# A change to a kernel

A Trainium2 kernel in raw Bass. Each change is traced through the code before it is run; then its result is given, and at the end why.

## The inputs

The reference program's inputs, by name, type and shape:

~~~text
x: float32 [16, 56, 512]
ctx_4096: float32 [16, 1500, 512]
L0_xattn_Wq: float32 [512, 512]
L0_xattn_bq: float32 [512]
L0_xattn_Wk: float32 [512, 512]
L0_xattn_bk: float32 [512]
L0_ffn_gate_w: float32 [16, 512]
L0_ffn_bias: float32 [16]
L0_ffn_Wg: float32 [16, 256, 512]
L0_ffn_Wu: float32 [16, 256, 512]
L0_ffn_Wd: float32 [16, 512, 256]
L0_ffn_Sg: float32 [256, 512]
L0_ffn_Su: float32 [256, 512]
L0_ffn_Sd: float32 [512, 256]
~~~

## The kernel

This version passes the check below. Parts that the changes do not touch are left out, as marked.

~~~python
import concourse.bass as bass
from concourse import mybir
from contextlib import ExitStack
import numpy as np
BATCH, TEXT, DIM = 16, 56, 512
CTX = 1500
EXPERTS, INNER, TOPK = 16, 256, 4
P = 128
KD = DIM // P
KI = INNER // P
PAIRS = BATCH // 2
HALF = P // 2
PAIR_TOKENS = 2 * TEXT
TOKENS = BATCH * TEXT
ROW_TILE = 125
ROW_TILES = CTX // ROW_TILE
SHIFT = P - ROW_TILE
GROUPS = 3
PER_GROUP = ROW_TILES // GROUPS
CHUNKS = 3
CHUNK = CTX // CHUNKS
SCALE = float(DIM) ** -0.5
EPS = 1e-5
REGION = 1024
TILES_MAX = -(-TOKENS // P)
DUMP = EXPERTS * REGION
WFREE = KD * 2 * INNER + KI * DIM
UP = KD * 2 * INNER
ROW = DIM + EXPERTS
SETS = 3
THIRDS = 3
THIRD = WFREE // THIRDS
LISTS = EXPERTS * TILES_MAX
TILES = 48
TABLES = 8
SHARED = TOKENS // P
T_TURNS, T_COL, T_EXPERT, T_PIECES, T_TURN, T_FIRST, T_LOAD, T_HALF = (i * TILES for i in range(TABLES))
C_ID, C_TRI, C_IOTA, C_REGION = 0, P, 2 * P, 2 * P + EXPERTS
C_VALID = C_REGION + EXPERTS
C_DUMP = C_VALID + 1
C_STEP = C_DUMP + TOPK
C_TOK = C_STEP + 1
C_THR = C_TOK + 1
C_ALL = C_THR + TILES_MAX
class Chain:
    def __init__(self, eng, sem):
        self.eng, self.sem, self.base, self.n = eng, sem, 0, 0
    def mark(self, ins):
        ins.then_inc(self.sem, 1)
        self.n += 1
    def link(self, ins):
        self.mark(ins)
        self.eng.wait_ge(self.sem, self.base + self.n)
    def body(self, start, i, per):
        self.base, self.n = start + i * per, 0
    def now(self):
        return self.base + self.n
def moe_attention_kernel(nc, x, ctx, ctx_t, wq, bq, wk, bk, gate_t, gate_b, experts, shared,
# ... lines 59 to 62 left out
    ALU, ACT, AX = mybir.AluOpType, mybir.ActivationFunctionType, mybir.AxisListType
    h_rows = nc.dram_tensor("h_rows", [TOKENS + P, ROW], fp32, kind="Internal").ap()
# ... lines 65 to 68 left out
    with es:
        def sb(name, shape, dt=fp32):
            return es.enter_context(nc.sbuf_tensor(name, shape, dt))
        def sem(name):
            return es.enter_context(nc.semaphore(name))
        def before(name, shape, later):
            with nc.sbuf_tensor(name, shape, fp32) as first:
                pass
            left = int(np.prod(shape[1:]))
            seconds = []
            for part, n, dt in later:
                seconds.append(sb(part, [P, n], dt))
                left -= n
            assert left >= 0
            if left:
                sb(f"{name}_rest", [P, left])
            return first, seconds
        with nc.sbuf_tensor("ctx_rows", [P, GROUPS, 2, PER_GROUP * DIM], fp32) as ctx_rows:
            with nc.sbuf_tensor("ctx_cols", [P, KD * 2 * CTX], fp32) as ctx_cols:
                with nc.sbuf_tensor("w_qk", [P, 2 * KD * DIM], fp32) as w_qk:
                    pass
                with nc.sbuf_tensor("w_qk_rest", [P, 2 * KD * DIM - WFREE], fp32):
                    with nc.sbuf_tensor("shared_hi", [P, WFREE], f32r) as shared_hi:
                        pass
        w_hi = sb("w_hi", [P, SETS * WFREE], f32r)
        w_lo = sb("w_lo", [P, SETS * WFREE], f32r)
        w_raw = sb("w_raw", [P, SETS * WFREE])
        sb("w_rest", [P, GROUPS * 2 * PER_GROUP * DIM + 2 * KD * CTX + 2 * KD * DIM - 3 * SETS * WFREE])
        xs = sb("xs", [P, PAIRS, DIM])
        w_fold = sb("w_fold", [P, KD, DIM])
        fold_cols = sb("fold_cols", [P, KD + 1])
        c_row = sb("c_row", [P, DIM])
        with nc.sbuf_tensor("shared_raw", [P, WFREE], fp32) as shared_raw:
# ... lines 102 to 174 left out
        behind = sb("behind", [P, 1])
        upto = sb("upto", [P, 1])
        dump_row = sb("dump_row", [P, 1])
        above = sb("above", [P, EXPERTS, TILES_MAX])
        n_tiles = sb("n_tiles", [P, EXPERTS])
        active = sb("active", [P, EXPERTS])
        tiles_upto = sb("tiles_upto", [P, EXPERTS])
        tiles_below = sb("tiles_below", [P, EXPERTS])
        turns_upto = sb("turns_upto", [P, EXPERTS])
        turns_below = sb("turns_below", [P, EXPERTS])
        over = sb("over", [P, EXPERTS])
        over_n = sb("over_n", [P, EXPERTS])
        over_on = sb("over_on", [P, EXPERTS])
        begun = sb("begun", [P, EXPERTS])
        begun_n = sb("begun_n", [P, EXPERTS])
        is_turn = sb("is_turn", [P, EXPERTS])
        is_turn_e = sb("is_turn_e", [P, EXPERTS])
        first_t = sb("first_t", [P, 1])
        end_t = sb("end_t", [P, 1])
        expert_t = sb("expert_t", [P, 1])
        col_t = sb("col_t", [P, 1])
        turn_t = sb("turn_t", [P, 1])
        size_t = sb("size_t", [P, 1])
        done_t = sb("done_t", [P, 1])
        share_t = sb("share_t", [P, THIRDS])
        ready_t = sb("ready_t", [P, THIRDS])
        thirds_t = sb("thirds_t", [P, 1])
        all_thirds = sb("all_thirds", [P, 1])
        all_turns = sb("all_turns", [P, 1])
        last_turn = sb("last_turn", [P, 1])
        is_first = sb("is_first", [P, 1])
        odd_t = sb("odd_t", [P, 1])
        halves = sb("halves", [P, TILES // 2])
        half_at = sb("half_at", [P, TILES // 2])
        none16 = sb("none16", [P, EXPERTS])
        tables = sb("tables", [P, TABLES])
        plan = sb("plan", [1, TABLES * TILES], i32)
        take_at = [sb(f"take_at{i}", [P, 1], i32) for i in range(2)]
        add_at = [sb(f"add_at{i}", [P, 1], i32) for i in range(2)]
        taken = [sb(f"taken{i}", [P, ROW]) for i in range(2)]
        taken_w = sb("taken_w", [P, 2])
        taken_hi = sb("taken_hi", [P, KD, P], f32r)
        taken_lo = sb("taken_lo", [P, KD, P], f32r)
        ident = cst[:, C_ID:C_ID + P]
        iota16 = cst[:, C_IOTA:C_IOTA + EXPERTS]
        valid = cst[:, C_VALID:C_VALID + 1]
        scores = es.enter_context(nc.psum_tensor("scores", [P, CHUNKS, 512], fp32))
        b3, b4, b5, b6, b7 = (es.enter_context(nc.psum_tensor(n, [P, 512], fp32))
# ... lines 223 to 244 left out
        raw_loaded, raw_ready, hi_ready, lo_ready = (sem(n) for n in ("raw_loaded", "raw_ready", "hi_ready", "lo_ready"))
        gathered, added, shared_taken = ([sem(f"{n}{i}") for i in range(2)] for n in ("gathered", "added", "shared_taken"))
        take_named, add_named = sem("take_named"), sem("add_named")
        tt_ready, taken_hi_ready, taken_lo_ready, w_ready = (sem(n) for n in ("tt_ready", "taken_hi_ready",
                                                                              "taken_lo_ready", "w_ready"))
        gu_ready, half_ready, gated_ready, z_rows_ready = (sem(n) for n in ("gu_ready", "half_ready", "gated_ready",
                                                                           "z_rows_ready"))
        zt_ready, zt_hi_ready, zt_lo_ready = sem("zt_ready"), sem("zt_hi_ready"), sem("zt_lo_ready")
        yt_ready, ysb_ready = sem("yt_ready"), sem("ysb_ready")
        folded_half = sem("folded_half")
        waited = sem("waited")
        dve_step, pool_step = sem("dve_step"), sem("pool_step")
        block = es.enter_context(nc.Block())
        def settle(eng):
            eng.sem_inc(waited, 1)
        def pair_of(turn):
            return (turn + PAIRS - 1) % PAIRS
        def load_x(eng, turn):
            for b in range(2):
                at = pair_of(turn) if isinstance(turn, int) else turn - 1
                done = x0_loaded if isinstance(turn, int) and turn == 0 else x_loaded
                eng.dma_start(xs[HALF * b:HALF * b + TEXT, bass.ds(turn, 1), :], x_v[b][:, bass.ds(at, 1), :]
                              ).then_inc(done, 16)
        def skip_of(turn):
            return SHIFT if isinstance(turn, int) and turn == 0 else 0
        def rows_in(turn):
            return ROW_TILE + skip_of(turn)
# ... lines 272 to 276 left out
        def entry(eng, table, at, most):
            return eng.value_load(plan[0:1, bass.ds(at + table, 1)], min_val=0, max_val=most)
        def inner_pairs(eng):
            return eng.value_load(plan[0:1, T_HALF:T_HALF + 1], min_val=TOKENS * TOPK // P // 2 - 2, max_val=TILES // 2 - 2)
# ... lines 281 to 283 left out
        def _(sp):
# ... lines 285 to 289 left out
            def load_cols(r, k):
                sp.dma_start(ctx_cols[:, k * 2 * CTX:(k + 1) * 2 * CTX],
                             ctx_t[bass.ds(r, 1), k, :, :].rearrange("a p n -> (a p) n")).then_inc(cols_loaded[k], 16)
            def load_rows(r, g, skip=0):
                for b in range(2):
                    rows = ctx_flat[bass.ds(r * (2 * CTX) + (b * CTX - skip * ROW_TILES), P * ROW_TILES), :]
                    sp.dma_start(ctx_rows[:, g, b, :],
                                 rows.rearrange("(p g c) d -> g p (c d)", g=GROUPS, c=PER_GROUP)[g]
                                 ).then_inc(rows_loaded[g], 16)
# ... lines 299 to 306 left out
            def reload_cols(r):
                for k in range(KD):
                    sp.wait_ge(cols_used, r * KD + (k + 1))
                    load_cols(r, k)
            def reload_rows(r):
                for g in range(GROUPS):
                    sp.wait_ge(rows_used, r * GROUPS + (g + 1))
                    load_rows(r, g)
# ... lines 315 to 319 left out
            def load_raw(k):
                e = entry(sp, T_LOAD, k, EXPERTS - 1)
                at = k % SETS * WFREE if isinstance(k, int) else sp.snap(k % SETS * WFREE, min_val=0,
                                                                        max_val=(SETS - 1) * WFREE)
                sp.dma_start(w_raw[:, bass.ds(at, WFREE)],
                             experts[bass.ds(e, 1), :, :].rearrange("a p n -> (a p) n")).then_inc(raw_loaded, 16)
                sp.wait_ge(raw_loaded, (k + 1) * 16)
                sp.sem_inc(raw_ready, THIRDS)
            for t in range(SHARED):
                if t == 0:
                    sp.wait_ge(h_stored, (PAIRS - 1) * 32 + 16)
                if t > 1:
                    sp.wait_ge(tt_ready, t - 1)
                if t == SHARED - 1:
                    sp.wait_ge(h_stored, PAIRS * 32 + 16)
# ... lines 335 to 341 left out
            n_turns = sp.value_load(plan[0:1, T_TURNS:T_TURNS + 1], min_val=TOPK, max_val=EXPERTS)
            with sp.Fori(SETS, n_turns) as k:
                sp.wait_ge(lo_ready, (k - (SETS - 1)) * THIRDS)
                settle(sp)
                load_raw(k)
        @block.gpsimd
        def _(pool):
            nc.gpsimd.memset(neg_half[:], -0.5).then_inc(pool_step, 1)
            nc.gpsimd.memset(zero_rows[:], 0.0).then_inc(init_ready, 1)
            pool.wait_ge(pool_step, 1)
            pool.wait_ge(init_ready, 1)
            for i in range(2):
                pool.dma_start(out[TOKENS + i * HALF:TOKENS + (i + 1) * HALF, :], zero_rows[0:HALF, 0:DIM]
                               ).then_inc(added[i], 16)
            def power(i):
                pool.wait_ge(var_ready, i + 1)
                nc.gpsimd.tensor_tensor(rstd[:], var_eps[:], neg_half[:], ALU.pow).then_inc(rstd_ready, 1)
            power(0)
            power(1)
            with pool.Fori(1, PAIRS - 1) as p:
                power(p * 2)
                power(p * 2 + 1)
            power(2 * PAIRS - 2)
            def add_shared(t):
                pool.wait_ge(ysb_ready, t + 1)
                nc.gpsimd.indirect_dma_start(
                    out[:, :], bass.IndirectOffsetOnAxis(ap=shared_at[:, t:t + 1], axis=0),
                    y_sb[:, t % 2 * DIM:(t % 2 + 1) * DIM], None, compute_op=ALU.add).then_inc(added[t % 2], 16)
            def gather(t, i):
                pool.wait_ge(take_named, t - (SHARED - 1))
                settle(pool)
                nc.gpsimd.indirect_dma_start(
                    taken[i][:, :], None, h_rows[:, :], bass.IndirectOffsetOnAxis(ap=take_at[i][:, 0:1], axis=0)
                    ).then_inc(gathered[i], 16)
            def add(t, i):
                first = entry(pool, T_FIRST, t - SHARED, TILES + SHARED)
                pool.wait_ge(added[0], pool.snap((first + 1) // 2 * 16 + 16, min_val=16, max_val=16 * TILES))
                settle(pool)
                pool.wait_ge(added[1], pool.snap(first // 2 * 16 + 16, min_val=16, max_val=16 * TILES))
                settle(pool)
                pool.wait_ge(add_named, t - (SHARED - 2))
                settle(pool)
                pool.wait_ge(ysb_ready, t + 1)
                settle(pool)
                nc.gpsimd.indirect_dma_start(
                    out[:, :], bass.IndirectOffsetOnAxis(ap=add_at[i][:, 0:1], axis=0), y_sb[:, i * DIM:(i + 1) * DIM],
                    None, compute_op=ALU.add).then_inc(added[i], 16)
            pool.wait_ge(shared_named, 1)
            power(2 * PAIRS - 1)
            pool.wait_ge(acc_stored, 2 * 32)
            add_shared(0)
            add_shared(1)
            add_shared(2)
            add_shared(3)
            pool.wait_ge(init_stored, 16)
            pool.wait_ge(h_stored, PAIRS * 32 + 16)
            pool.wait_ge(plan_ready, 1)
            n_inner = inner_pairs(pool)
            gather(SHARED, 1)
            gather(SHARED + 1, 0)
# ... lines 402 to 406 left out
            add_shared(6)
            with pool.Fori(0, n_inner - 1) as pair:
                for k in range(2):
                    t = pair * 2 + (SHARED + k)
# ... lines 411 to 416 left out
            for i in range(2):
                pool.wait_ge(added[i], n_inner * 16 + 48 + (SHARED + 1 - i) // 2 * 16)
        @block.tensor
        def _(pe):
            def transposes(bank, src):
                for k in range(KD):
                    last = nc.tensor.transpose(bank[:, k * P:(k + 1) * P], src[:, k * P:(k + 1) * P], ident)
                return last
            def x_transpose(p, bank):
                pe.wait_ge(xn_ready, p + 1)
                transposes(bank, xn).then_inc(xt_ready, 1)
# ... lines 428 to 444 left out
            def fold_c():
                for k in range(KD):
                    last = nc.tensor.matmul(b3[:, :], bk_sb[:, k:k + 1].to_broadcast([P, P]), wq_sb[:, k, :],
                                            start=(k == 0), stop=(k == KD - 1))
                last.then_inc(fold_ready, 1)
            def project(p):
                pe.wait_ge(xnt_ready, p + 1)
                for m in range(KD):
                    for k in range(KD):
                        last = nc.tensor.matmul(b7[:, m * P:(m + 1) * P], w_fold[:, k, m * P:(m + 1) * P],
                                                xn_t[:, k, :], start=(k == 0), stop=(k == KD - 1))
                last.then_inc(g_ready, 1)
# ... lines 457 to 469 left out
            def transpose_probs(p, g):
                bank = (b4, b5)[g % 2]
                if g == 0:
                    pe.wait_ge(probs_ready, p + 1)
                if g == 2:
                    pe.wait_ge(ptt_ready, p * GROUPS + 1)
                for c in range(PER_GROUP):
                    at, n = (g * PER_GROUP + c) * P + SHIFT - skip_of(p), rows_in(p)
                    last = nc.tensor.transpose(bank[0:n, c * P:(c + 1) * P], probs[:, at:at + n], ident)
                last.then_inc(pt_ready, 1)
            def attend(p, g):
                pe.wait_ge(ptt_ready, p * GROUPS + (g + 1))
                pe.wait_ge(rows_loaded[g], (p + 1) * 32)
                for c in range(PER_GROUP):
                    for b in range(2):
                        at = (g * PER_GROUP + c) * P + HALF * b
                        first, end = g + c == 0, g * PER_GROUP + c == ROW_TILES - 1
                        last = nc.tensor.matmul(b3[HALF * b:HALF * (b + 1), :],
                                                probs_t[0:rows_in(p), at:at + HALF],
                                                ctx_rows[0:rows_in(p), g, b, c * DIM:(c + 1) * DIM],
                                                start=first, stop=end)
                last.then_inc(rows_used, 1)
            def h_transpose(r, bank):
                pe.wait_ge(h_ready, r + 1)
                transposes(bank, h).then_inc(ht_ready, 1)
            def gate(r, bank):
                pe.wait_ge(htt_ready, r + 1)
                for k in range(KD):
                    last = nc.tensor.matmul(bank[:, 0:EXPERTS], h_t_now[:, k, :], gate_sb[:, k, :],
                                            start=(k == 0), stop=(k == KD - 1))
                last.then_inc(gate_ready, 1)
            def ranks(r):
                pe.wait_ge(mask_ready, r + 1)
                nc.tensor.matmul(scores[:, 0, 0:EXPERTS], tri[:], mask[:], start=True, stop=True)
                nc.tensor.matmul(scores[:, 0, EXPERTS:2 * EXPERTS], ones[:], mask[:], start=True, stop=True
                                 ).then_inc(rank_ready, 1)
            def fill_lists(r):
                pe.wait_ge(spread_ready, r + 1)
                for e in range(EXPERTS):
                    at = 2 * EXPERTS + e * 2 * TILES_MAX
                    last = nc.tensor.matmul(scores[:, 0, at:at + 2 * TILES_MAX], spread[:, e, :],
                                            named[:, e, :, :].rearrange("p j c -> p (j c)"), start=True, stop=True)
                last.then_inc(lists_ready, 1)
            def lay_tables():
                pe.wait_ge(tables_ready, 1)
                for i in range(TABLES):
                    last = nc.tensor.matmul(scores[0:1, 2, i * TILES:(i + 1) * TILES], tables[:, i:i + 1],
                                            ident[:, 0:TILES], start=True, stop=True)
                last.then_inc(table_rows_ready, 1)
# ... lines 519 to 570 left out
            def taken_transpose(t, i):
                pe.wait_ge(gathered[i], (t - SHARED) // 2 * 16 + 16)
                settle(pe)
                transposes(b4, taken[i]).then_inc(tt_ready, 1)
            def shared_transpose(t):
                pe.wait_ge(shared_taken[t % 2], t // 2 * 16 + 16)
                transposes(b4, taken[t % 2]).then_inc(tt_ready, 1)
            def part(bank, a, w, at, k, n, start=False, stop=False):
                return nc.tensor.matmul(bank, a[:, k, :], w[:, bass.ds(at + k * n, n)], start=start, stop=stop)
            def up_hi(t, i, hi, lo, at):
                pe.wait_ge(taken_hi_ready, t + 1)
                settle(pe)
                for k in range(KD):
                    part(tile_banks[i][:, :], taken_hi, hi, at, k, 2 * INNER, start=(k == 0))
                    part(tile_banks[i][:, :], taken_hi, lo, at, k, 2 * INNER)
            def up_lo(t, i, hi, at):
                pe.wait_ge(taken_lo_ready, t + 1)
                settle(pe)
                for k in range(KD):
                    last = part(tile_banks[i][:, :], taken_lo, hi, at, k, 2 * INNER, stop=(k == KD - 1))
                last.then_inc(gu_ready, 1)
            def z_transpose(t):
                pe.wait_ge(z_rows_ready, t + 1)
                settle(pe)
                for i in range(KI):
                    last = nc.tensor.transpose(b5[:, i * P:(i + 1) * P], z_rows[:, i * P:(i + 1) * P], ident)
                last.then_inc(zt_ready, 1)
# ... lines 598 to 611 left out
            def turn_of(t):
                turn = entry(pe, T_TURN, t - SHARED, EXPERTS - 1)
                return turn, pe.snap(turn % SETS * WFREE, min_val=0, max_val=(SETS - 1) * WFREE)
            def split_turn(turn):
                pe.wait_ge(lo_ready, turn * THIRDS + THIRDS)
                settle(pe)
            pe.wait_ge(ptt_ready, PAIRS * GROUPS)
            shared_transpose(0)
            attend(last_pair, 2)
            pe.wait_ge(rank_read, last_pair)
            pe.wait_ge(shared_lo_ready, THIRDS)
            up_hi(0, 0, shared_hi, shared_lo, 0)
            up_lo(0, 0, shared_hi, 0)
# ... lines 625 to 677 left out
            def held(register):
                return pe.snap(register, min_val=0, max_val=(SETS - 1) * WFREE)
# ... lines 680 to 698 left out
        def _(act):
            def copy_x_t(p, bank):
                act.wait_ge(xt_ready, p + 1)
                nc.scalar.copy(xn_t[:].rearrange("p k n -> p (k n)"), bank[:, :]).then_inc(xnt_ready, 1)
            def softmax(p):
                act.wait_ge(bias_ready, p + 1)
                nc.scalar.activation(probs_of_rows, scores[:, :, 0:CHUNK].rearrange("p n (c q) -> p n c q", q=ROW_TILE),
                                     ACT.Exp, bias=exp_bias[:], scale=SCALE, accum_out=row_sum[:]
                                     ).then_inc(probs_ready, 1)
            def copy_probs_t(p):
                for g in range(GROUPS):
                    act.wait_ge(pt_ready, p * GROUPS + (g + 1))
                    nc.scalar.copy(probs_t[0:rows_in(p), g * PER_GROUP * P:(g + 1) * PER_GROUP * P],
                                   (b4, b5)[g % 2][0:rows_in(p), :]).then_inc(ptt_ready, 1)
            def copy_h_t(r, bank):
                act.wait_ge(ht_ready, r + 2)
                nc.scalar.copy(h_t_now[:].rearrange("p k n -> p (k n)"), bank[:, :]).then_inc(htt_ready, 1)
            def store_h(r):
                act.wait_ge(weights_ready, r + 1)
                settle(act)
                for b in range(2):
                    at = r * PAIR_TOKENS + b * TEXT
                    if not isinstance(r, int):
                        at = act.snap(at, min_val=0, max_val=TOKENS - TEXT)
                    act.dma_start(h_rows[bass.ds(at, TEXT), :],
                                  h[HALF * b:HALF * b + TEXT, :]).then_inc(h_stored, 16)
            def gate_exp(r, bank):
                act.wait_ge(gate_ready, r + 1)
                nc.scalar.activation(g_exp[:], bank[:, 0:EXPERTS], ACT.Exp, scale=-1.0).then_inc(gexp_ready, 1)
            def store_acc(first, n):
                act.wait_ge(x1_ready, first + n)
                at = pair_of(first)
                for b in range(2):
                    act.dma_start(out_v[b][:, at:at + n, :], xs[HALF * b:HALF * b + TEXT, first:first + n, :]
                                  ).then_inc(acc_stored, 16)
# ... lines 734 to 767 left out
            def third_hi(at):
                nc.scalar.copy(w_hi[:, bass.ds(at, THIRD)], w_raw[:, bass.ds(at, THIRD)]).then_inc(hi_ready, 1)
            def thirds_hi(n):
                act.wait_ge(raw_ready, n + 1)
                settle(act)
                third_hi(act.snap(n % (SETS * THIRDS) * THIRD, min_val=0, max_val=(SETS * THIRDS - 1) * THIRD))
            def taken_to_hi(t):
                act.wait_ge(tt_ready, t + 1)
                settle(act)
                nc.scalar.copy(taken_hi[:].rearrange("p k n -> p (k n)"), b4[:, :]).then_inc(taken_hi_ready, 1)
            def half(t, i):
                act.wait_ge(gu_ready, t + 1)
                settle(act)
                nc.scalar.activation(half_tanh[:], tile_banks[i][:, 0:INNER], ACT.Tanh, scale=0.5).then_inc(half_ready, 1)
            def z_to_hi(t):
                act.wait_ge(zt_ready, t + 1)
                settle(act)
                nc.scalar.copy(zt_hi_cols[:], b5[:, 0:INNER]).then_inc(zt_hi_ready, 1)
            def keep_y(t, i):
                act.wait_ge(yt_ready, t + 1)
                settle(act)
                act.wait_ge(added[i], t // 2 * 16 + 16)
                settle(act)
                nc.scalar.copy(y_sb[:, i * DIM:(i + 1) * DIM], y_banks[i]).then_inc(ysb_ready, 1)
            def name_add(t, i):
                col = entry(act, T_COL, t - SHARED, LISTS + EXPERTS - 1)
                nc.scalar.copy(add_at[i][:], list_to[:, bass.ds(col, 1)]).then_inc(add_named, 1)
            done = act.alloc_register("act_thirds")
            act.reg_mov(done, THIRDS)
            def more_thirds(t):
                upto = entry(act, T_PIECES, t - SHARED, THIRDS * EXPERTS)
                with act.If_lt(done, upto):
                    act.wait_ge(yt_ready, t - 1)
                    settle(act)
                    with act.Fori(act.snap(done, min_val=0, max_val=THIRDS * EXPERTS), upto) as n:
                        thirds_hi(n)
                    act.reg_mov(done, upto)
# ... lines 805 to 831 left out
            act.wait_ge(rows_used, GROUPS * PAIRS)
            act.wait_ge(raw_ready, THIRDS)
            third_hi(0)
            z_to_hi(5)
# ... lines 836 to 842 left out
            def step(t, i):
                z_to_hi(t - 1)
                half(t, i)
                taken_to_hi(t + 1)
                keep_y(t - 2, i)
                if not isinstance(t, int):
                    name_add(t - 2, i)
                more_thirds(t + 1)
# ... lines 851 to 867 left out
        def _(dve):
            ch = Chain(dve, dve_step)
            def normalise(i, src, dst, done):
                settle(dve)
                ch.link(nc.vector.bn_stats(stats[:], src))
                settle(dve)
                ch.link(nc.vector.bn_aggr(mean_var[:], stats[:]))
                nc.vector.tensor_scalar_add(var_eps[:], mean_var[:, 1:2], EPS).then_inc(var_ready, 1)
                dve.wait_ge(rstd_ready, i + 1)
                nc.vector.tensor_scalar(dst, src, mean_var[:, 0:1], rstd[:], ALU.subtract, ALU.mult
                                        ).then_inc(done, 1)
            def pair_x(p):
                return xs[:, bass.ds(p, 1), :].rearrange("p a n -> p (a n)")
            def norm_x(p, i):
                if isinstance(p, int) and p == 0:
                    dve.wait_ge(pad_loaded, 32)
                    dve.wait_ge(x0_loaded, 32)
                else:
                    dve.wait_ge(x_loaded, p * 32)
                    dve.wait_ge(xt_ready, p)
                normalise(i, pair_x(p), xn[:, :], xn_ready)
            def finish_attention(r, i):
                dve.wait_ge(probs_ready, r + 1)
                ch.link(nc.vector.reciprocal(row_inv[:], row_sum[:]))
                dve.wait_ge(rows_used, (r + 1) * GROUPS)
                nc.vector.scalar_tensor_tensor(pair_x(r), b3[:, :], row_inv[:], pair_x(r), ALU.mult, ALU.add
                                               ).then_inc(x1_ready, 1)
                dve.wait_ge(x1_ready, r + 1)
                dve.wait_ge(h_stored, r * 32 + 16)
                dve.wait_ge(ht_ready, r + 1)
                normalise(i, pair_x(r), h[:, 0:DIM], h_ready)
            def score_max(p):
                dve.wait_ge(cols_used, (p + 1) * KD)
                ch.link(nc.vector.reduce_max(row_max[:], scores[:, :, 0:CHUNK], axis=AX.XY))
                ch.link(nc.vector.tensor_scalar(max_c[:], row_max[:], c_sb[:], -SCALE, ALU.add, ALU.mult))
                nc.vector.scalar_tensor_tensor(exp_bias[:], c_sb[:], SCALE, max_c[:], ALU.mult, ALU.add
                                               ).then_inc(bias_ready, 1)
            def add_g_bias(p):
                dve.wait_ge(g_ready, p + 1)
                nc.vector.tensor_tensor(g_t[:], b7[:, :].rearrange("p (k n) -> p k n", k=KD),
                                        fold_cols[:, 0:KD].unsqueeze(2).to_broadcast([P, KD, P]), ALU.add
                                        ).then_inc(gt_ready, 1)
            def row_bias(p):
                dve.wait_ge(xn_ready, p + 1)
                ch.link(nc.vector.scalar_tensor_tensor(c_products[:], xn[:], 1.0,
                                                       c_row[:], ALU.mult, ALU.mult, accum_out=c_sum[:]))
                ch.link(nc.vector.tensor_tensor(c_sb[:], c_sum[:], fold_cols[:, KD:], ALU.add))
            def pick(r):
# ... lines 916 to 927 left out
                ch.link(nc.vector.reduce_sum(picked[:], onehot[:].rearrange("p k e -> p e k"), axis=AX.X))
                nc.vector.tensor_scalar(mask[:], picked[:], valid, None, ALU.mult).then_inc(mask_ready, 1)
            def weigh(r):
                ch.link(nc.vector.reduce_sum(w_sum[:], top[:, 0:TOPK], axis=AX.X))
                ch.link(nc.vector.tensor_scalar_add(w_inv[:], w_sum[:], 1e-20))
                ch.link(nc.vector.reciprocal(w_sum[:], w_inv[:]))
                ch.link(nc.vector.tensor_scalar(w_half[:], top[:, 0:TOPK], w_sum[:], 0.5, ALU.mult, ALU.mult))
                ch.link(nc.vector.tensor_tensor(weighted[:], onehot[:],
                                                w_half[:].unsqueeze(2).to_broadcast([P, TOPK, EXPERTS]), ALU.mult))
                nc.vector.reduce_sum(h[:, DIM:ROW], weighted[:].rearrange("p k e -> p e k"), axis=AX.X
                                     ).then_inc(weights_ready, 1)
# ... lines 939 to 951 left out
            def enter(r):
                for c in range(2):
                    ch.mark(nc.vector.tensor_scalar(named[:, :, :, c], in_tile[:],
                                                    token_parts[:, bass.ds(r, 1), c:c + 1].rearrange("p a c -> p (a c)"),
                                                    None, ALU.mult))
                nc.vector.tensor_tensor(spread[:], place_b[:].unsqueeze(2).to_broadcast([P, EXPERTS, P]),
                                        iota_b[:].unsqueeze(1).to_broadcast([P, EXPERTS, P]), ALU.is_equal
                                        ).then_inc(spread_ready, 1)
            def take_lists(r):
                dve.wait_ge(lists_ready, r + 1)
                ch.mark(nc.vector.tensor_tensor(lists[:].rearrange("p l c -> p (l c)"), lists[:].rearrange("p l c -> p (l c)"),
                                                scores[:, 0, 2 * EXPERTS:2 * EXPERTS + 2 * LISTS], ALU.add))
                dve.wait_ge(dve_step, ch.now())
                dve.sem_inc(rank_read, 1)
# ... lines 966 to 970 left out
            ch.mark(nc.vector.scalar_tensor_tensor(
                iota128[:].rearrange("p (a b) -> p a b", b=EXPERTS),
                iota16[:, 0:P // EXPERTS].unsqueeze(2).to_broadcast([P, P // EXPERTS, EXPERTS]), float(EXPERTS),
                iota16.unsqueeze(1).to_broadcast([P, P // EXPERTS, EXPERTS]), ALU.mult, ALU.add))
            nc.vector.memset(none16[:], 0.0)
            ch.mark(nc.vector.reduce_sum(behind[:], cst[:, C_TRI:C_TRI + P], axis=AX.X))
            for i in range(PAIRS):
                ch.link(nc.vector.tensor_scalar_add(token[:, i:i + 1], cst[:, C_TOK:C_TOK + 1],
                                                    float(i * PAIR_TOKENS)))
            ch.link(nc.vector.tensor_scalar(half_at[:], iota128[:, 0:TILES // 2], 2.0, 4.0, ALU.mult, ALU.add))
            ch.mark(nc.vector.tensor_scalar_add(iota_b[:], iota128[:], 1.0))
            ch.mark(nc.vector.tensor_scalar(upto[:], behind[:], -1.0, float(P - 1), ALU.mult, ALU.add))
            ch.link(nc.vector.tensor_scalar_add(dump_row[:], behind[:], float(TOKENS + P)))
            ch.link(nc.vector.tensor_scalar(early[:], upto[:], float(PAIR_TOKENS), float(TOKENS), ALU.is_lt, ALU.mult))
            ch.link(nc.vector.tensor_scalar(shared_place[:], cst[:, C_THR:C_ALL], upto[:], -float(PAIR_TOKENS), ALU.add,
                                            ALU.add))
            ch.link(nc.vector.tensor_tensor(shared_place[:, 0:1], shared_place[:, 0:1], early[:], ALU.add))
            nc.vector.tensor_copy(shared_at[:], shared_place[:]).then_inc(shared_named, 1)
            for rows in (list_at, list_to):
                ch.mark(nc.vector.tensor_scalar(rows[:, LISTS:], dump_row[:].to_broadcast([P, EXPERTS]), -float(P), None,
                                                ALU.add))
            wide = [P, PAIRS, TILES_MAX]
            ch.link(nc.vector.tensor_tensor(token_over[:], token[:].unsqueeze(2).to_broadcast(wide),
                                            cst[:, C_THR:C_ALL].unsqueeze(1).to_broadcast(wide), ALU.is_ge))
            ch.link(nc.vector.reduce_sum(token_parts[:, :, 0], token_over[:], axis=AX.X))
            ch.link(nc.vector.scalar_tensor_tensor(token_parts[:, :, 1], token_parts[:, :, 0], -float(P), token[:],
                                                   ALU.mult, ALU.add))
            ch.mark(nc.vector.tensor_scalar_add(token_parts[:, :, 1], token_parts[:, :, 1], float(P)))
            ch.link(nc.vector.memset(probs_slots[:, :, :, 0:SHIFT], 0.0))
            norm_x(0, 0)
# ... lines 1001 to 1016 left out
            def body(p):
                finish_attention(p - 1, p * 2)
                if not isinstance(p, int):
                    norm_x(p + 1, p * 2 + 1)
                score_max(p)
                pick(p - 1)
                weigh(p - 1)
                if not isinstance(p, int):
                    add_g_bias(p + 1)
                    row_bias(p + 1)
            dve.wait_ge(shared_loaded, 16)
            for n in range(THIRDS):
                dve.wait_ge(shared_hi_ready, n + 1)
                nc.vector.tensor_tensor(shared_lo[:, n * THIRD:(n + 1) * THIRD], shared_raw[:, n * THIRD:(n + 1) * THIRD],
                                        shared_hi[:, n * THIRD:(n + 1) * THIRD], ALU.subtract
                                        ).then_inc(shared_lo_ready, 1)
            start, per = ch.now(), 32
# ... lines 1034 to 1040 left out
            def list_rows():
                ch.link(nc.vector.tensor_scalar(empty[:], lists[:, :, 0], 0.5, None, ALU.is_lt))
                ch.mark(nc.vector.tensor_scalar(fill[:], empty[:], dump_row[:], -float(P), ALU.mult, ALU.add))
                ch.link(nc.vector.scalar_tensor_tensor(raw_at[:], lists[:, :, 0], float(P), lists[:, :, 1], ALU.mult, ALU.add))
                ch.mark(nc.vector.tensor_tensor(list_at[:, 0:LISTS], raw_at[:], fill[:], ALU.add))
                ch.link(nc.vector.tensor_tensor(place_at[:], raw_at[:], fill[:], ALU.add))
                ch.link(nc.vector.tensor_scalar(wrapped[:], place_at[:], float(PAIR_TOKENS), float(TOKENS), ALU.is_lt, ALU.mult))
                ch.link(nc.vector.scalar_tensor_tensor(wrapped[:], empty[:], float(PAIR_TOKENS), wrapped[:], ALU.mult, ALU.add))
                ch.mark(nc.vector.scalar_tensor_tensor(list_to[:, 0:LISTS], place_at[:], -float(PAIR_TOKENS), wrapped[:], ALU.add,
                                                       ALU.add))
                dve.wait_ge(dve_step, ch.now())
                dve.sem_inc(list_named, 1)
            def count_tiles():
                wide = [P, EXPERTS, TILES_MAX]
                ch.link(nc.vector.tensor_tensor(above[:], base[:].unsqueeze(2).to_broadcast(wide),
                                                cst[:, C_THR:C_ALL].unsqueeze(1).to_broadcast(wide), ALU.is_gt))
                ch.link(nc.vector.reduce_sum(n_tiles[:], above[:], axis=AX.X))
                ch.mark(nc.vector.tensor_scalar_min(active[:], n_tiles[:], 1.0))
                ch.link(nc.vector.tensor_tensor_scan(tiles_upto[:], none16[:], n_tiles[:], 0.0, ALU.add, ALU.add))
                ch.mark(nc.vector.tensor_tensor(tiles_below[:], tiles_upto[:], n_tiles[:], ALU.subtract))
                ch.link(nc.vector.tensor_tensor_scan(turns_upto[:], none16[:], active[:], 0.0, ALU.add, ALU.add))
                ch.link(nc.vector.tensor_tensor(turns_below[:], turns_upto[:], active[:], ALU.subtract))
            def find_turns():
                ch.mark(nc.vector.tensor_scalar(over[:], tiles_upto[:], upto[:], None, ALU.is_le))
                ch.mark(nc.vector.tensor_scalar(begun[:], tiles_below[:], upto[:], None, ALU.is_le))
                ch.link(nc.vector.tensor_scalar(is_turn[:], turns_below[:], upto[:], None, ALU.is_equal))
                ch.mark(nc.vector.reduce_sum(expert_t[:], over[:], axis=AX.X))
                ch.mark(nc.vector.tensor_tensor(over_n[:], over[:], n_tiles[:], ALU.mult))
                ch.mark(nc.vector.tensor_tensor(over_on[:], over[:], active[:], ALU.mult))
                ch.mark(nc.vector.tensor_tensor(begun_n[:], begun[:], n_tiles[:], ALU.mult))
                ch.link(nc.vector.tensor_tensor(is_turn_e[:], is_turn[:], active[:], ALU.mult))
                ch.mark(nc.vector.reduce_sum(first_t[:], over_n[:], axis=AX.X))
                ch.mark(nc.vector.reduce_sum(turn_t[:], over_on[:], axis=AX.X))
                ch.mark(nc.vector.reduce_sum(end_t[:], begun_n[:], axis=AX.X))
                ch.mark(nc.vector.reduce_sum(all_turns[:], active[:], axis=AX.X))
            def fill_tables():
                ch.link(nc.vector.tensor_tensor(is_turn_e[:], is_turn_e[:], iota16, ALU.mult))
                ch.mark(nc.vector.scalar_tensor_tensor(col_t[:], expert_t[:], float(TILES_MAX), upto[:], ALU.mult, ALU.add))
                ch.mark(nc.vector.tensor_tensor(size_t[:], end_t[:], first_t[:], ALU.subtract))
                ch.mark(nc.vector.tensor_tensor(done_t[:], upto[:], first_t[:], ALU.subtract))
                ch.mark(nc.vector.tensor_scalar_add(last_turn[:], all_turns[:], -1.0))
                ch.mark(nc.vector.tensor_scalar(all_thirds[:], all_turns[:], float(THIRDS), None, ALU.mult))
                ch.mark(nc.vector.tensor_tensor(is_first[:], first_t[:], upto[:], ALU.is_equal))
                ch.link(nc.vector.tensor_scalar(halves[:], half_at[:], tiles_upto[:, EXPERTS - 1:EXPERTS], None, ALU.is_lt))
                ch.mark(nc.vector.tensor_scalar(share_t[:], iota16[:, 1:1 + THIRDS], size_t[:], 1.0 / THIRDS, ALU.mult, ALU.mult))
                ch.mark(nc.vector.tensor_scalar_add(done_t[:], done_t[:], 1.25))
                ch.mark(nc.vector.tensor_tensor(tables[:, 1:2], col_t[:], first_t[:], ALU.subtract))
                ch.mark(nc.vector.tensor_scalar_min(tables[:, 2:3], expert_t[:], float(EXPERTS - 1)))
                ch.mark(nc.vector.tensor_tensor(tables[:, 4:5], turn_t[:], last_turn[:], ALU.min))
                ch.mark(nc.vector.scalar_tensor_tensor(tables[:, 5:6], first_t[:], float(SHARED), is_first[:], ALU.add, ALU.mult))
                ch.mark(nc.vector.reduce_sum(tables[:, 6:7], is_turn_e[:], axis=AX.X))
                ch.mark(nc.vector.reduce_sum(tables[:, 7:8], halves[:], axis=AX.X))
                ch.link(nc.vector.tensor_copy(tables[:, 0:1], all_turns[:]))
                ch.link(nc.vector.tensor_scalar(ready_t[:], share_t[:], done_t[:], None, ALU.is_le))
                ch.link(nc.vector.reduce_sum(thirds_t[:], ready_t[:], axis=AX.X))
                ch.link(nc.vector.scalar_tensor_tensor(thirds_t[:], turn_t[:], float(THIRDS), thirds_t[:], ALU.mult, ALU.add))
                ch.link(nc.vector.tensor_scalar_add(thirds_t[:], thirds_t[:], float(THIRDS)))
                ch.mark(nc.vector.tensor_tensor(tables[:, 3:4], thirds_t[:], all_thirds[:], ALU.min))
                dve.wait_ge(dve_step, ch.now())
                dve.sem_inc(tables_ready, 1)
            def third_lo(at):
                nc.vector.tensor_tensor(w_lo[:, bass.ds(at, THIRD)], w_raw[:, bass.ds(at, THIRD)],
                                        w_hi[:, bass.ds(at, THIRD)], ALU.subtract).then_inc(lo_ready, 1)
            done = dve.alloc_register("dve_thirds")
            dve.reg_mov(done, THIRDS)
            def more_thirds(t):
                upto_t = entry(dve, T_PIECES, t - SHARED, THIRDS * EXPERTS)
                with dve.If_lt(done, upto_t):
                    with dve.Fori(dve.snap(done, min_val=0, max_val=THIRDS * EXPERTS), upto_t) as n:
                        dve.wait_ge(hi_ready, n + 1)
                        settle(dve)
                        third_lo(dve.snap(n % (SETS * THIRDS) * THIRD, min_val=0, max_val=(SETS * THIRDS - 1) * THIRD))
                    dve.reg_mov(done, upto_t)
            def taken_to_lo(t):
                dve.wait_ge(taken_hi_ready, t + 1)
                settle(dve)
                nc.vector.tensor_tensor(taken_lo[:].rearrange("p k n -> p (k n)"), b4[:, :],
                                        taken_hi[:].rearrange("p k n -> p (k n)"), ALU.subtract
                                        ).then_inc(taken_lo_ready, 1)
            def name_take(t, i):
                col = entry(dve, T_COL, t - SHARED, LISTS + EXPERTS - 1)
                nc.vector.tensor_copy(take_at[i][:], list_at[:, bass.ds(col, 1)]).then_inc(take_named, 1)
            def take_weight(t, i):
                e = entry(dve, T_EXPERT, t - SHARED, EXPERTS - 1)
                nc.vector.tensor_copy(taken_w[:, i:i + 1], taken[i][:, bass.ds(e + DIM, 1)]).then_inc(w_ready, 1)
            def z_to_lo(t):
                dve.wait_ge(zt_hi_ready, t + 1)
                settle(dve)
                nc.vector.tensor_tensor(zt_lo_cols[:], b5[:, 0:INNER], zt_hi_cols[:], ALU.subtract
                                        ).then_inc(zt_lo_ready, 1)
            def silu_rows(t, i):
                gate_rows(t, i)
                dve.wait_ge(w_ready, t - (SHARED - 1))
                settle(dve)
                dve.wait_ge(gated_ready, t + 1)
                settle(dve)
                nc.vector.scalar_tensor_tensor(z_rows[:], gated_rows[:], taken_w[:, i:i + 1], tile_banks[i][:, INNER:], ALU.mult,
                                               ALU.mult).then_inc(z_rows_ready, 1)
            def shared_silu(t):
                gate_rows(t, t % 2)
                dve.wait_ge(gated_ready, t + 1)
                nc.vector.scalar_tensor_tensor(z_rows[:], gated_rows[:], 0.5, tile_banks[t % 2][:, INNER:], ALU.mult,
                                               ALU.mult).then_inc(z_rows_ready, 1)
            def gate_rows(t, i):
                dve.wait_ge(half_ready, t + 1)
                settle(dve)
                nc.vector.scalar_tensor_tensor(gated_rows[:], half_tanh[:], 1.0, tile_banks[i][:, 0:INNER], ALU.add,
                                               ALU.mult).then_inc(gated_ready, 1)
# ... lines 1149 to 1153 left out
            take_lists(last_pair - 1)
            taken_to_lo(0)
            finish_attention(last_pair, 2 * PAIRS - 1)
            shared_silu(0)
            taken_to_lo(1)
            z_to_lo(0)
            shared_silu(1)
            taken_to_lo(2)
            pick(last_pair)
            weigh(last_pair)
            z_to_lo(1)
            rank_rows(last_pair)
            shared_silu(2)
            taken_to_lo(3)
            z_to_lo(2)
            count_tiles()
            find_turns()
            shared_silu(3)
            taken_to_lo(4)
            fill_tables()
            z_to_lo(3)
# ... lines 1175 to 1177 left out
            shared_silu(4)
            taken_to_lo(5)
            z_to_lo(4)
            take_lists(last_pair)
            list_rows()
            dve.wait_ge(plan_ready, 1)
            name_take(SHARED, 1)
            shared_silu(5)
            taken_to_lo(6)
            name_take(SHARED + 1, 0)
            dve.wait_ge(hi_ready, 1)
            third_lo(0)
            z_to_lo(5)
            dve.wait_ge(hi_ready, 2)
            third_lo(THIRD)
            shared_silu(6)
            dve.wait_ge(hi_ready, THIRDS)
            third_lo(2 * THIRD)
            n_inner = inner_pairs(dve)
            taken_to_lo(SHARED)
            take_weight(SHARED, 1)
            name_take(SHARED + 2, 1)
            def step(t, i):
                z_to_lo(t - 1)
                silu_rows(t, i)
                taken_to_lo(t + 1)
                take_weight(t + 1, 1 - i)
                name_take(t + 3, 1 - i)
                more_thirds(t + 1)
            more_thirds(SHARED)
            step(SHARED, 1)
            with dve.Fori(0, n_inner + 1) as pair:
                for k in range(2):
                    step(pair * 2 + (SHARED + 1 + k), k)
            t = n_inner * 2 + (SHARED + 3)
            z_to_lo(t - 1)
            silu_rows(t, 0)
            z_to_lo(t)
def _constants():
    q = np.arange(P)
    c = np.zeros((P, C_ALL), np.float32)
    c[:, C_ID:C_ID + P] = np.eye(P)
    c[:, C_TRI:C_TRI + P] = q[:, None] < q[None, :]
    c[:, C_IOTA:C_IOTA + EXPERTS] = np.arange(EXPERTS)
    c[:, C_REGION:C_REGION + EXPERTS] = np.arange(EXPERTS) * REGION
    real = (q % HALF) < TEXT
# ... lines 1224 to 1229 left out
    lists = np.zeros((P, DUMP // P, 2), np.int32)
    lists[:, :, 0] = TOKENS + np.arange(DUMP // P)[None, :] % P
    return c, lists.reshape(P, -1), np.zeros((HALF - TEXT, PAIRS, DIM), np.float32)
def kernel(**inputs):
# ... lines 1234 to 1238 left out
    def split(w):
        return w.reshape(KD, P, -1).transpose(1, 0, 2)
    def expert(wg, wu, wd):
        gu = np.stack([wg.swapaxes(-1, -2), wu.swapaxes(-1, -2)], -2)
        lead = gu.shape[:-3]
        gu = np.moveaxis(gu.reshape(*lead, KD, P, 2 * INNER), -3, -2).reshape(*lead, P, -1)
        dn = wd.swapaxes(-1, -2).reshape(*lead, KI, P, DIM)
        dn = np.moveaxis(dn, -3, -2).reshape(*lead, P, -1)
        return np.concatenate([gu, dn], -1)
# ... lines 1248 to 1259 left out
    for name, v in arrays.items():
        v = np.ascontiguousarray(v)
        ins[f"in_{name}"] = v
        aps[name] = nc.dram_tensor(f"in_{name}", v.shape, mybir.dt.from_np(v.dtype), kind="ExternalInput").ap()
    out = nc.dram_tensor("out_0", [TOKENS + P, DIM], mybir.dt.float32, kind="ExternalOutput").ap()
# ... lines 1265 to 1270 left out
~~~

## The check

Each version is built for the chip and then run in the instruction-level simulator with its race detector on. The run must end, and the outputs must be finite and agree with the reference within bounds. A version can fail by a data race, a semaphore race, a deadlock, NaN or inf, wrong values, a read of memory that it has not written, or a refusal by the build. The simulator fills memory that was never written with NaN and refuses most reads of bytes that still belong to an earlier tile.

## Change 1, to the kernel above

~~~diff
--- before.py
+++ after.py
@@ -194,11 +194,12 @@
         expert_t = sb("expert_t", [P, 1])
         col_t = sb("col_t", [P, 1])
         turn_t = sb("turn_t", [P, 1])
-        size_t = sb("size_t", [P, 1])
-        done_t = sb("done_t", [P, 1])
-        share_t = sb("share_t", [P, THIRDS])
-        ready_t = sb("ready_t", [P, THIRDS])
-        thirds_t = sb("thirds_t", [P, 1])
+        is_last = sb("is_last", [P, 1])
+        per_tile = sb("per_tile", [P, 1])
+        rate_t = sb("rate_t", [P, 1])
+        line_t = sb("line_t", [P, 1])
+        need_t = sb("need_t", [P, 1])
+        most_t = sb("most_t", [P, 1])
         all_thirds = sb("all_thirds", [P, 1])
         all_turns = sb("all_turns", [P, 1])
         last_turn = sb("last_turn", [P, 1])
@@ -369,6 +370,8 @@
                     y_sb[:, t % 2 * DIM:(t % 2 + 1) * DIM], None, compute_op=ALU.add).then_inc(added[t % 2], 16)
             def gather(t, i):
                 pool.wait_ge(take_named, t - (SHARED - 1))
+                settle(pool)
+                pool.wait_ge(tt_ready, t - 1)
                 settle(pool)
                 nc.gpsimd.indirect_dma_start(
                     taken[i][:, :], None, h_rows[:, :], bass.IndirectOffsetOnAxis(ap=take_at[i][:, 0:1], axis=0)
@@ -1076,14 +1079,16 @@
             def fill_tables():
                 ch.link(nc.vector.tensor_tensor(is_turn_e[:], is_turn_e[:], iota16, ALU.mult))
                 ch.mark(nc.vector.scalar_tensor_tensor(col_t[:], expert_t[:], float(TILES_MAX), upto[:], ALU.mult, ALU.add))
-                ch.mark(nc.vector.tensor_tensor(size_t[:], end_t[:], first_t[:], ALU.subtract))
-                ch.mark(nc.vector.tensor_tensor(done_t[:], upto[:], first_t[:], ALU.subtract))
+                ch.mark(nc.vector.tensor_scalar(is_last[:], end_t[:], -1.0, upto[:], ALU.add, ALU.is_equal))
+                ch.mark(nc.vector.reciprocal(per_tile[:], tiles_upto[:, EXPERTS - 1:EXPERTS]))
                 ch.mark(nc.vector.tensor_scalar_add(last_turn[:], all_turns[:], -1.0))
                 ch.mark(nc.vector.tensor_scalar(all_thirds[:], all_turns[:], float(THIRDS), None, ALU.mult))
                 ch.mark(nc.vector.tensor_tensor(is_first[:], first_t[:], upto[:], ALU.is_equal))
+                ch.link(nc.vector.tensor_tensor(rate_t[:], all_thirds[:], per_tile[:], ALU.mult))
                 ch.link(nc.vector.tensor_scalar(halves[:], half_at[:], tiles_upto[:, EXPERTS - 1:EXPERTS], None, ALU.is_lt))
-                ch.mark(nc.vector.tensor_scalar(share_t[:], iota16[:, 1:1 + THIRDS], size_t[:], 1.0 / THIRDS, ALU.mult, ALU.mult))
-                ch.mark(nc.vector.tensor_scalar_add(done_t[:], done_t[:], 1.25))
+                ch.mark(nc.vector.scalar_tensor_tensor(line_t[:], upto[:], 1.0, rate_t[:], ALU.add, ALU.mult))
+                ch.mark(nc.vector.tensor_tensor(need_t[:], turn_t[:], is_last[:], ALU.add))
+                ch.mark(nc.vector.tensor_tensor(most_t[:], turn_t[:], is_first[:], ALU.subtract))
                 ch.mark(nc.vector.tensor_tensor(tables[:, 1:2], col_t[:], first_t[:], ALU.subtract))
                 ch.mark(nc.vector.tensor_scalar_min(tables[:, 2:3], expert_t[:], float(EXPERTS - 1)))
                 ch.mark(nc.vector.tensor_tensor(tables[:, 4:5], turn_t[:], last_turn[:], ALU.min))
@@ -1091,11 +1096,11 @@
                 ch.mark(nc.vector.reduce_sum(tables[:, 6:7], is_turn_e[:], axis=AX.X))
                 ch.mark(nc.vector.reduce_sum(tables[:, 7:8], halves[:], axis=AX.X))
                 ch.link(nc.vector.tensor_copy(tables[:, 0:1], all_turns[:]))
-                ch.link(nc.vector.tensor_scalar(ready_t[:], share_t[:], done_t[:], None, ALU.is_le))
-                ch.link(nc.vector.reduce_sum(thirds_t[:], ready_t[:], axis=AX.X))
-                ch.link(nc.vector.scalar_tensor_tensor(thirds_t[:], turn_t[:], float(THIRDS), thirds_t[:], ALU.mult, ALU.add))
-                ch.link(nc.vector.tensor_scalar_add(thirds_t[:], thirds_t[:], float(THIRDS)))
-                ch.mark(nc.vector.tensor_tensor(tables[:, 3:4], thirds_t[:], all_thirds[:], ALU.min))
+                ch.mark(nc.vector.tensor_scalar(need_t[:], need_t[:], float(THIRDS), float(THIRDS), ALU.mult, ALU.add))
+                ch.link(nc.vector.tensor_scalar(most_t[:], most_t[:], float(THIRDS), float(SETS * THIRDS), ALU.mult, ALU.add))
+                ch.link(nc.vector.scalar_tensor_tensor(line_t[:], line_t[:], float(THIRDS + 1), most_t[:], ALU.add, ALU.min))
+                ch.link(nc.vector.tensor_tensor(line_t[:], line_t[:], need_t[:], ALU.max))
+                ch.mark(nc.vector.tensor_tensor(tables[:, 3:4], line_t[:], all_thirds[:], ALU.min))
                 dve.wait_ge(dve_step, ch.now())
                 dve.sem_inc(tables_ready, 1)
             def third_lo(at):
@@ -1121,6 +1126,8 @@
                 col = entry(dve, T_COL, t - SHARED, LISTS + EXPERTS - 1)
                 nc.vector.tensor_copy(take_at[i][:], list_at[:, bass.ds(col, 1)]).then_inc(take_named, 1)
             def take_weight(t, i):
+                dve.wait_ge(gathered[i], (t - SHARED) // 2 * 16 + 16)
+                settle(dve)
                 e = entry(dve, T_EXPERT, t - SHARED, EXPERTS - 1)
                 nc.vector.tensor_copy(taken_w[:, i:i + 1], taken[i][:, bass.ds(e + DIM, 1)]).then_inc(w_ready, 1)
             def z_to_lo(t):
@@ -1194,15 +1201,15 @@
             dve.wait_ge(hi_ready, THIRDS)
             third_lo(2 * THIRD)
             n_inner = inner_pairs(dve)
-            taken_to_lo(SHARED)
             take_weight(SHARED, 1)
             name_take(SHARED + 2, 1)
+            taken_to_lo(SHARED)
             def step(t, i):
+                take_weight(t + 1, 1 - i)
+                name_take(t + 3, 1 - i)
                 z_to_lo(t - 1)
                 silu_rows(t, i)
                 taken_to_lo(t + 1)
-                take_weight(t + 1, 1 - i)
-                name_take(t + 3, 1 - i)
                 more_thirds(t + 1)
             more_thirds(SHARED)
             step(SHARED, 1)
~~~

### Trace

1. The diff, hunk by hunk.
 - Buffers: `size_t`, `done_t`, `share_t`, `ready_t`, `thirds_t` go; `is_last`, `per_tile`, `rate_t`, `line_t`, `need_t`, `most_t` arrive, all `[P, 1]` fp32.
 - `gather` (Pool): adds `pool.wait_ge(tt_ready, t - 1)` and a settle before the DMA into `taken[i]`.
 - `fill_tables` (DVE), first part: new operations for `is_last`, `per_tile`, `rate_t`, `line_t`, `need_t`, `most_t`, chained through `dve_step`.
 - `fill_tables`, second part: column 3 of `tables` (T_PIECES) now comes from `line_t`, `most_t`, `need_t`, `all_thirds`.
 - `take_weight` (DVE): adds a wait on `gathered[i]`.
 - DVE tail: `take_weight` and `name_take` move ahead of `taken_to_lo(SHARED)`, and to the top of `step`.

2. Buffers. Five names with 9 floats per partition become six with 6 floats, so there is no growth of note. Every printed use of the old names lies in the replaced lines. Closed.

3. `gather`. Does it overwrite `taken[i]` while PE reads it? `gather(7, 1)` waits `tt_ready` at 6. `shared_transpose(0)` to `shared_transpose(5)` give six increments, and number 5 is the last reader of `taken[1]`. `gather(8, 0)` waits 7, which covers `shared_transpose(6)`. In general `gather(t)` waits t-1, which includes `taken_transpose(t - 2, i)`. The DVE reader `take_weight(t - 2)` precedes `name_take(t)`, whose `take_named` the gather awaits. Both readers are covered.

4. `take_weight` and `name_take` moved. `take_weight(t+1, 1-i)` reads `taken[1-i]`. Formerly `taken_to_lo(t+1)` preceded it, and that brought gather completion through PE and ACT. Now `dve.wait_ge(gathered[i], (t - SHARED) // 2 * 16 + 16)` does so directly. For t=7 the value is 16 on `gathered[1]`, for t=8 it is 16 on `gathered[0]`, for t=9 it is 32 on `gathered[1]`. `name_take(t+3, 1-i)` then overwrites `take_at[1-i]`, whose reader `gather(t+1)` is complete by the same wait. The next increment of that semaphore, from `gather(t+3)`, waits for both `take_named` and `tt_ready`, so it follows both waiters. No semaphore race here.

5. `taken_w`. `take_weight(t+1, 1-i)` writes the column that `silu_rows(t-1, 1-i)` read, now before `z_to_lo(t-1)`, which used to give a formal order. This is a write after a read on one queue, later in issue order, and ScalarE and VectorE queues are strict FIFO. The risk is small but is not closed by any wait. `silu_rows(t, i)` itself reads the other column and still waits `w_ready`.

6. Could the earlier `gathered` wait deadlock? ACT's `step` runs `taken_to_hi(t + 1)` before `keep_y(t - 2, i)`, so in the passing order Pool must issue `gather(t+3)` before `add(t)`. Hence `gather(t+1)` stands behind `add(t-3)` at most, which needs `keep_y(t-3)` in ACT's step t-1. The DVE inputs to that include `z_to_lo(t-3)`, `silu_rows(t-2)` and `taken_to_lo(t-1)`, all in DVE steps up to t-1. Part of the Pool loop and of PE's order is left out; nothing printed forms a cycle.

7. The new pieces bound. `most_t` is `(turn - is_first) * 3 + 9`. ACT's `more_thirds(t)` waits `yt_ready` at t-1, so tiles through t-2 are done and tile t-1 belongs to turn `turn - is_first`. Three sets starting with that turn are exactly `(turn - is_first + 3) * 3` thirds. `need_t` is `(turn + is_last) * 3 + 3`, which never exceeds `most_t`, and which gives the next turn at its predecessor's last tile as the old count did. At tile 0, `most_t` is -3 + 9 = 6. A fractional `line_t` lies between integers, so either rounding stays in bounds. The arithmetic holds.

8. The chain in `fill_tables`. `Chain.mark` only attaches an increment, and `Chain.link` calls `self.mark(ins)` and then `self.eng.wait_ge(...)`. The wait therefore comes after the linked instruction and protects only what follows it. In issue order:
 - `ch.link(... is_turn_e ...)`: waits for everything up to itself.
 - `ch.mark` `col_t`
 - `ch.mark` `is_last`
 - `ch.mark(nc.vector.reciprocal(per_tile[:], ...))`
 - `ch.mark` `last_turn`
 - `ch.mark(nc.vector.tensor_scalar(all_thirds[:], all_turns[:], ...))`
 - `ch.mark` `is_first`
 - `ch.link(nc.vector.tensor_tensor(rate_t[:], all_thirds[:], per_tile[:], ALU.mult))`

 Numbering the first link n, `per_tile` increments to n+3, `all_thirds` to n+5, `is_first` to n+6 and `rate_t` to n+7. The last wait before `rate_t` is for n. The next is for n+7, after `rate_t`. Does any other wait stand between? None: there is no `wait_ge` and no `link` among the marks.

 So `rate_t` reads `per_tile` and `all_thirds` with nothing ordering those writes before it. The Trainium skill's VectorE page says that the pipeline drain does not make a same-engine read-after-write safe, and that a semaphore is needed in general. It adds that one intervening DVE operation removed the staleness in its measurement. Here `is_first` intervenes, so silicon might give the right number, but that is an observed spacing and not a synchronisation. A race detector counts semaphores.

9. Does the former code have such a read? `size_t` and `done_t` were marked, then `ch.link(... halves ...)` read only `half_at` and `tiles_upto`, both settled earlier, and `share_t` and the `done_t` update came after that link. In `count_tiles`, `active` is marked, then `tiles_upto` is linked, and only later is `active` read. In `find_turns`, `over` and `begun` are marked and are read after the `is_turn` link. The former code always put a wait between a mark and its reader on VectorE, from a link that is not itself the reader or from an explicit `dve.wait_ge`. The new `rate_t` line breaks that pattern.

10. The remaining new reads. `line_t` reads `rate_t` after two links. `need_t` and `most_t` read `is_last` and `is_first` after them too. The in-place `need_t` and `most_t` updates follow the link on `tables[:, 0:1]`. The `line_t` min follows the link on `most_t`, the max follows a link that covers `need_t`, and the final min follows another. These are ordered. Operands are fp32 SBUF tensors, scalars and immediates on VectorE, of forms used elsewhere. `tiles_upto`'s last column is a total of tiles, so the reciprocal is of a positive number.

11. Weighing. The `rate_t` read at step 8 is straight-line code met once on every run, before any expert tile, and lies entirely in printed lines. The `taken_w` reordering at step 5 is weaker and comes later. No deadlock or wrong bound was found. The forecast is that the detector reports an unordered write and read of `all_thirds` or `per_tile` on the vector engine.

Verdict before the run: it fails with a data race (chance of passing: 7 in 100).

### Result

The version failed with a data race.

~~~text
RaceCondition: Single-core race (core 0)
READ(all_thirds) without proper synchronization with prior op WRITE(all_thirds) which is DVE instruction #410, but this READ is only synchronized with DVE instructions through #405.
Prior Instruction I-3272 : DVE TensorScalarPtr out=[dt.float32@all_thirds_set:[[1, 128], [1, 1]]] in=[dt.float32@all_turns_set:[[1, 128], [1, 1]], 3] op0=AluOpType.mult reverse0=False op1=AluOpType.bypass reverse1=False apply_transpose=False is_tensor_scalar_addr=False is_scalar_tensor_tensor=False is_tensor_tensor_scan=False negate_second_output=False  update:S[dve_step]++1
Current Instruction I-3274 : DVE TensorTensor out=[dt.float32@rate_t_set:[[1, 128], [1, 1]]] in=[dt.float32@all_thirds_set:[[1, 128], [1, 1]], dt.float32@per_tile_set:[[1, 128], [1, 1]]] op=AluOpType.mult  update:S[dve_step]++1
~~~

## Trying a fix

Step 8 found it: `rate_t` reads `all_thirds`, DVE write #410, synchronised only through #405, where `is_turn_e` was linked. `per_tile` is equally exposed. A wait must precede `rate_t`; linking `is_first` covers both. Step 5's unordered overwrite of `taken_w` needs a wait too.

~~~diff
--- before.py
+++ after.py
@@ -1084,5 +1084,5 @@
                 ch.mark(nc.vector.tensor_scalar_add(last_turn[:], all_turns[:], -1.0))
                 ch.mark(nc.vector.tensor_scalar(all_thirds[:], all_turns[:], float(THIRDS), None, ALU.mult))
-                ch.mark(nc.vector.tensor_tensor(is_first[:], first_t[:], upto[:], ALU.is_equal))
+                ch.link(nc.vector.tensor_tensor(is_first[:], first_t[:], upto[:], ALU.is_equal))
                 ch.link(nc.vector.tensor_tensor(rate_t[:], all_thirds[:], per_tile[:], ALU.mult))
                 ch.link(nc.vector.tensor_scalar(halves[:], half_at[:], tiles_upto[:, EXPERTS - 1:EXPERTS], None, ALU.is_lt))
@@ -1127,4 +1127,6 @@
                 nc.vector.tensor_copy(take_at[i][:], list_at[:, bass.ds(col, 1)]).then_inc(take_named, 1)
             def take_weight(t, i):
+                dve.wait_ge(z_rows_ready, t - 1)
+                settle(dve)
                 dve.wait_ge(gathered[i], (t - SHARED) // 2 * 16 + 16)
                 settle(dve)
~~~

Linking `is_first` waits for #411, so #410 and `per_tile` are complete before `rate_t`; the increment count stays the same. For `take_weight(t)`, count t - 1 on `z_rows_ready` proves `silu_rows(t - 2)` finished reading that column, and its producer is already issued, so no deadlock arises. The remaining risk is a second fault in the moved waits, the new piece schedule or the left-out Pool and PE loops. Chance of passing: 82 in 100.

The patched version passed the check.

The pass confirms that the detector accepts both added waits together; the patched version was not run on a chip. Linking `is_first` cures the fault, with the whole change kept. It gives up the freedom to issue `rate_t` before `is_first` has finished. The `z_rows_ready` wait was not tested alone, so its need is not proven; it holds `take_weight` until `silu_rows(t - 2)` is done. The printed `fill_tables` lines show no further place to mend.

## Why change 1 failed

A link orders what follows it, never its own reads: `Chain.link` calls `self.mark(ins)` and only then `self.eng.wait_ge(...)`. Before the change, the reader of `all_thirds`, the final minimum, stood after several links. The rule comes from the code. The VectorE page measured that one intervening DVE instruction removed the staleness, and `is_first` stands between here, so harm on a chip is unclear.

The trace in hindsight. Step 8 decided it, and step 9's contrast holds in the printed DVE lines. Step 5's doubt, `taken_w` overwritten with no wait after `silu_rows(t-1)`, was not reached by the failing run, and the pass does not settle it, because the patched version orders that overwrite by `dve.wait_ge(z_rows_ready, t - 1)`. Step 6 rested partly on left-out Pool and PE lines; the run of the patched version ended without a deadlock. Step 3 took `take_named` to cover the earlier `take_weight`, which leans on in-order completion on VectorE.

To carry over. When operations are added to a marked and linked chain on VectorE, check for each read that a wait stands between the marked write and the reader; a link whose wait comes after its own instruction does not protect that instruction's operands.
